# A change to a kernel

A Trainium2 kernel in Tile for eight cores. Each change is traced through the code before it is run; then its result is given, and at the end why.

## The inputs

From the reference program:

~~~python
kernel_name = 'mk_decoder_postln_d1_seqx_r4_1c490b'
~~~

The reference program's inputs, by name, type and shape, before any split over the cores:

~~~text
x: bfloat16 [16, 256, 512]
fside_S2_0: bfloat16 [256]
ctx_2048: bfloat16 [16, 256, 512]
L0_attn_w_norm: bfloat16 [512]
L0_attn_W_in: bfloat16 [2576, 512]
L0_attn_w_conv: bfloat16 [1024, 1, 4]
L0_attn_dt_bias: bfloat16 [16]
L0_attn_A_log: bfloat16 [16]
L0_attn_W_h2i: bfloat16 [1024, 16]
L0_attn_W_out: bfloat16 [512, 1024]
L0_xattn_k: bfloat16 [32, 512]
L0_ffn_W: bfloat16 [512, 512]
L0_ffn_b: bfloat16 [512]
L0_ffn_lora_A: bfloat16 [8, 16, 512]
L0_ffn_lora_B: bfloat16 [8, 512, 16]
L0_ffn_gate_w: bfloat16 [8, 512]
L0_ffn_gate_b: bfloat16 [8]
~~~

## The kernel

This version passes the check below.

~~~python
import numpy as np
import ml_dtypes
import concourse.tile as tile
import concourse.bass as bass
from concourse import mybir
from concourse.libnrt import TRN2_NUM_CORES_PER_NODE, PhysicalAddress, get_dma_mask_from_physical, logical_to_physical_core_id
BF = mybir.dt.bfloat16
F32 = mybir.dt.float32
U16 = mybir.dt.uint16
ALU = mybir.AluOpType
ACT = mybir.ActivationFunctionType
N_CORES = 8
def _gather_plan(node_id_4):
    phys = [logical_to_physical_core_id(lg, node_id_4, trn_type="TRN2") for lg in range(TRN2_NUM_CORES_PER_NODE)]
    plan = {}
    bits = lambda first, rs: sum(get_dma_mask_from_physical(phys[first + r], phys[first]).bit_count() for r in rs)
    for lg, ps in enumerate(phys):
        first = lg - lg % N_CORES
        pd = phys[first]
        total = (bits(first, range(1, 4)), bits(first, range(4, N_CORES)))
        plan[ps] = (lg % N_CORES, pd, get_dma_mask_from_physical(ps, pd), total)
    return plan
def input_shard_spec():
    ax = ("core_a", "core_b", "hbm")
    return {"x": (ax, None, None), "ctx_2048": (ax, None, None)}
def _const_table():
    I = np.eye(128)
    J = I[::-1]
    bo = np.kron(np.eye(8), np.kron(np.ones((8, 8)), np.eye(2)))
    sel16 = np.zeros((128, 256))
    for h in range(16):
        sel16[h, h * 16:(h + 1) * 16] = 1.0
    selx = np.zeros((128, 8, 16))
    for c in range(8):
        selx[:64, c, 2 * c] = 1.0 / 64
        selx[64:, c, 2 * c + 1] = 1.0 / 64
    selT = np.zeros((128, 2, 128))
    for p in range(128):
        for t in range(2):
            selT[p, t, t * 8 + p // 16::32] = 1.0
    t = np.concatenate([I, selx.reshape(128, -1), selT.reshape(128, -1), J, bo, 2 * I, sel16, np.repeat(I, 2, axis=1)], axis=1)
    return t.astype(ml_dtypes.bfloat16)
def kernel(tc, ins, outs):
    nc = tc.nc
    out = outs[0]
    x_d, ctx_d = ins["x"], ins["ctx_2048"]
    tabn = _const_table()
    ncol = tabn.shape[1]
    tab_d = nc.inline_tensor(tabn, name="ctab")
    iota_d = nc.inline_tensor(np.tile(np.arange(8, dtype=np.float32), (128, 1)), name="iota8")
    kpad_d = nc.dram_tensor("kpad", [32, 640], BF)
    import contextlib
    es = contextlib.ExitStack()
    with es:
        wp = es.enter_context(tc.sbuf_pool(name="w", bufs=1))
        ps = es.enter_context(tc.psum_pool(name="ps", bufs=1))
        BUFS = dict(pj=3, cv=2, acc=2, tr=1)
        TAG = dict(pbc="pj", pxi="pj", pz="pj", pdt="pj", pcv="cv", pyi00="acc", pyi02="cv", pyi10="cv", pyi12="pj", pga="cv", pxt="tr", ptx="acc", pc="acc", pr="acc", pw="acc", pwarm="acc", pxm="cv", pgr="cv", py="tr", pdr="cv", pgk="acc",
                   pY="pj", pt4="acc", pt32="cv", pr1="acc", pr2="cv", po="acc", pf="pj")
        def psum(name, dt=F32, shape=(128, 512)):
            t = TAG.get(name, "tr")
            return ps.tile(list(shape), dt, name=name, tag=t, bufs=BUFS[t])
        krev = wp.tile([32, 640], BF, name="krev")
        nc.gpsimd.memset(krev[:], 0.0)
        grow = wp.tile([1, 138], BF, name="grow")
        nc.gpsimd.memset(grow[:], 0.0)
        warm = wp.tile([128, 512], BF, name="warm")
        nc.vector.memset(warm[:], 0.0)
        nc.scalar.preload_act_table_set("natural_log_exp_and_others")
        skip = wp.tile([128, 4], BF, name="skip")
        x_sb = wp.tile([128, 4, 512], BF, name="x_sb")
        def ldx(p):
            for b in range(2):
                nc.sync.dma_start(out=x_sb[b:128:2, 2 * p:2 * p + 2, :], in_=x_d[b, 128 * p:128 * p + 128, :].rearrange("(q t) d -> t q d", q=2))
        tab = wp.tile([128, ncol], BF, name="tab")
        wn = wp.tile([128, 512], BF, name="wn")
        WiT = wp.tile([128, 4, 2576], BF, name="WiT")
        Wi = ins["L0_attn_W_in"]
        def wi(a, n):
            nc.sync.dma_start_transpose(out=WiT[:, :, a:a + n], in_=Wi[a:a + n, :])
        ldx(0)
        ldx(1)
        nc.sync.dma_start(out=wn[:], in_=bass.AP(tensor=ins["L0_attn_w_norm"], offset=0, ap=[[0, 128], [1, 512]]))
        nc.sync.dma_start(out=tab[:, 0:512], in_=tab_d[:, 0:512])
        wi(2048, 528)
        dtb = wp.tile([16, 1], BF, name="dtb")
        nc.gpsimd.dma_start(out=dtb[:], in_=ins["L0_attn_dt_bias"][:].unsqueeze(1))
        alog = wp.tile([128, 2], BF, name="alog")
        for t in range(2):
            nc.gpsimd.dma_start(out=alog[:, t:t + 1], in_=bass.AP(tensor=ins["L0_attn_A_log"], offset=8 * t, ap=[[1, 8], [0, 16], [1, 1]]))
        wcv = wp.tile([128, 8, 4], BF, name="wcv")
        nc.gpsimd.dma_start(out=wcv[:], in_=ins["L0_attn_w_conv"].rearrange("(c p) o k -> p c (o k)", p=128))
        for q in range(4):
            nc.gpsimd.dma_start(out=skip[:, q:q + 1], in_=bass.AP(tensor=ins["fside_S2_0"], offset=64 * q, ap=[[1, 64], [0, 2], [1, 1]]))
        wi(1024, 256)
        wi(1280, 256)
        nc.sync.dma_start(out=tab[:, 512:ncol], in_=tab_d[:, 512:ncol])
        wi(1536, 256)
        wi(1792, 256)
        kraw = wp.tile([32, 512], BF, name="kraw")
        nc.sync.dma_start(out=kraw[:], in_=ins["L0_xattn_k"][:, :])
        wi(0, 512)
        wi(512, 512)
        wh = wp.tile([128, 8, 32], BF, name="wh")
        nc.gpsimd.memset(wh[:, :, 16:32], 0.0)
        nc.sync.dma_start(out=wh[:, :, 0:16], in_=ins["L0_attn_W_h2i"].rearrange("(c p) h -> p c h", p=128))
        ctxi = nc.dram_tensor("ctxi", [512, 512], BF)
        nc.sync.dma_start(out=ctxi.rearrange("(t b) d -> t b d", b=2), in_=ctx_d.rearrange("b t d -> t b d"))
        ctx = wp.tile([128, 4, 512], BF, name="ctx")
        WoT = wp.tile([128, 8, 512], BF, name="WoT")
        nc.sync.dma_start_transpose(out=WoT[:], in_=ins["L0_attn_W_out"][:, :])
        ctxT = wp.tile([128, 4, 512], BF, name="ctxT")
        ctxR = wp.tile([128, 4, 512], BF, name="ctxR")
        ctr = nc.dram_tensor("ctr", [128, 2048], BF)
        ctrev = nc.dram_tensor("ctrev", [128, 2048], BF)
        nc.sync.dma_start_transpose(out=ctxT[:], in_=ctxi[:, :])
        nc.sync.dma_start(out=ctx[:], in_=ctxi.rearrange("(q p) d -> p q d", q=4))
        WfT = wp.tile([128, 4, 512], BF, name="WfT")
        GA = wp.tile([128, 4, 144], BF, name="GA")
        I = tab[:, 0:128]
        SELX = tab[:, 128:256].rearrange("p (c m) -> p c m", c=8)
        SELT = tab[:, 256:512].rearrange("p (c m) -> p c m", c=2)
        J = tab[:, 512:640]
        BO = tab[:, 640:768]
        I2 = tab[:, 768:896]
        SEL16 = tab[0:16, 896:1152]
        IP = tab[:, 1152:1408].rearrange("p (a b) -> p a b", b=2)
        nc.gpsimd.tensor_copy(out=krev[:, 0:512], in_=kraw[:, ::-1])
        nc.sync.dma_start(out=kpad_d[:, :], in_=krev[:])
        tp = es.enter_context(tc.sbuf_pool(name="tp", bufs=3))
        Tg = []
        for g in range(4):
            Tt = tp.tile([128, 8, 512], BF, name="T", tag="T")
            Tg.append(Tt)
            nc.sync.dma_start(out=Tt[:],
                              in_=bass.AP(tensor=kpad_d, offset=g * 8 * 640, ap=[[1, 128], [640, 8], [1, 512]]))
            if g == 0:
                nc.sync.dma_start(out=ctr[:, :], in_=ctxT[:].rearrange("p k t -> p (k t)"))
                nc.sync.dma_start(out=ctrev.rearrange("p (k t) -> k p t", k=4), in_=ctr[::-1, :].rearrange("p (k t) -> k p t", k=4))
            if g == 1:
                nc.sync.dma_start(out=ctxR[:].rearrange("p k t -> p (k t)"), in_=ctrev[:, :])
                nc.sync.dma_start_transpose(out=WfT[:], in_=ins["L0_ffn_W"][:, :])
                nc.sync.dma_start_transpose(out=GA[:, :, 0:128], in_=ins["L0_ffn_lora_A"].rearrange("e r d -> (e r) d"))
                gw = wp.tile([8, 512], BF, name="gw")
                nc.sync.dma_start(out=gw[:], in_=ins["L0_ffn_gate_w"][:, :])
                brow = wp.tile([128, 512], BF, name="brow")
                nc.sync.dma_start(out=brow[:], in_=bass.AP(tensor=ins["L0_ffn_b"], offset=0, ap=[[0, 128], [1, 512]]))
                nc.sync.dma_start(out=grow[:, 128:136], in_=ins["L0_ffn_gate_b"][:].unsqueeze(0))
                lBn = wp.tile([128, 4, 8, 16], BF, name="lBn")
                for t in range(4):
                    nc.sync.dma_start(out=lBn[:, t], in_=ins["L0_ffn_lora_B"][:, t * 128:(t + 1) * 128, :].rearrange("e p r -> p e r"))
                iota = wp.tile([128, 8], F32, name="iota")
                nc.sync.dma_start(out=iota[:], in_=iota_d[:, :])
        ones = wp.tile([1, 128], BF, name="ones")
        nc.vector.memset(ones[:], 1.0)
        pwarm = psum("pwarm")
        for i in range(18):
            nc.tensor.matmul(pwarm[:], warm[:, 0:128], warm[:], start=True, stop=True)
        sp = es.enter_context(tc.sbuf_pool(name="s", bufs=2))
        xnT = wp.tile([128, 4, 2, 2, 128], BF, name="xnT")
        epsr = wp.tile([128, 1], F32, name="epsr")
        nc.vector.memset(epsr[:], 1.1920929e-07)
        def after(a, b):
            tc.add_manual_dep(a.ins, b.ins.name, mybir.DependencyInfo(mybir.DependencyClass.NoSync, mybir.DependencyReason.DATA), reason="order")
        last = {}
        def rms(p):
            ss = sp.tile([128, 2], F32, name="ss")
            pt = psum("ptx", BF, (128, 4, 2, 128))
            xws = []
            for l in range(2):
                junk = sp.tile([128, 512], BF, name="junk", tag="mine0", bufs=1)
                nc.scalar.activation(out=junk[:], in_=x_sb[:, 2 * p + l], func=ACT.Square, accum_out=ss[:, l:l + 1])
                xw = sp.tile([128, 512], BF, name="xw", tag="xx", bufs=4)
                nc.vector.tensor_tensor(out=xw[:], in0=x_sb[:, 2 * p + l], in1=wn[:], op=ALU.mult)
                xws.append(xw)
            lns = sp.tile([128, 2], F32, name="lns")
            nc.scalar.activation(out=lns[:], in_=ss[:], func=ACT.Ln, scale=1.0 / 512, bias=epsr[:])
            rst = sp.tile([128, 2], F32, name="rst")
            last["rms"] = nc.scalar.activation(out=rst[:], in_=lns[:], func=ACT.Exp, scale=-0.5)
            for l in range(2):
                xn = sp.tile([128, 512], BF, name="xn", tag="xx", bufs=4)
                nc.vector.tensor_scalar(out=xn[:], in0=xws[l][:], scalar1=rst[:, l:l + 1], scalar2=None, op0=ALU.mult)
                for kt in range(4):
                    nc.tensor.transpose(pt[:, kt, l], xn[:, kt * 128:(kt + 1) * 128], I)
            nc.vector.tensor_copy(out=xnT[:, :, p], in_=pt[:])
        wcv32 = wp.tile([128, 32], F32, name="wcv32")
        with tc.high_priority():
            rms(0)
        for i in range(4):
            nc.tensor.matmul(pwarm[:], warm[:, 0:128], warm[:], start=True, stop=True)
        rms(1)
        dtb32 = wp.tile([16, 1], F32, name="dtb32")
        nA = wp.tile([128, 2], F32, name="nA")
        dt16 = wp.tile([16, 512], BF, name="dt16")
        dA = wp.tile([128, 2, 2, 128, 2], F32, name="dA")
        def dt_all():
            nc.gpsimd.tensor_copy(out=dtb32[:], in_=dtb[:])
            after(nc.scalar.activation(out=nA[:], in_=alog[:], func=ACT.Exp), last["rms"])
            nc.gpsimd.tensor_scalar(out=nA[:], in0=nA[:], scalar1=-1.0, scalar2=None, op0=ALU.mult)
            pdt = psum("pdt", F32, (128, 512))
            for kt in range(4):
                nc.tensor.matmul(pdt[0:16, :], WiT[:, kt, 2048:2064], xnT[:, kt].rearrange("p a b t -> p (a b t)"), start=(kt == 0), stop=(kt == 3))
            dab = wp.tile([16, 512], F32, name="dab")
            nc.scalar.activation(out=dab[:], in_=pdt[0:16, :], func=ACT.Abs, bias=dtb32[:])
            nc.scalar.activation(out=dab[:], in_=dab[:], func=ACT.Exp, scale=-1.0)
            nc.scalar.activation(out=dab[:], in_=dab[:], func=ACT.Ln, bias=1.0)
            drl = wp.tile([16, 512], F32, name="drl")
            nc.vector.tensor_scalar(out=drl[:], in0=pdt[0:16, :], scalar1=dtb32[:], scalar2=0.0, op0=ALU.add, op1=ALU.max)
            nc.vector.tensor_tensor(out=dt16[:], in0=drl[:], in1=dab[:], op=ALU.add)
            for t in range(2):
                pd = psum("pdr")
                nc.tensor.matmul(pd[:], SEL16[:, t * 128:(t + 1) * 128], dt16[:], start=True, stop=True)
                last["dA"] = nc.scalar.activation(out=dA[:, t].rearrange("p a t b -> p (a t b)"), in_=pd[:], func=ACT.Exp, scale=nA[:, t:t + 1])
        dg = wp.tile([128, 128, 16], BF, name="dg")
        whT = wp.tile([128, 2, 128], BF, name="whT")
        def conv_setup():
            nc.gpsimd.tensor_copy(out=wcv32[:], in_=wcv[:].rearrange("p c k -> p (c k)"))
            wcp = wcv[:, 0:4].rearrange("p c k -> p (c k)").rearrange("p (a b) -> p a b", b=2)
            for h in range(2):
                qs = slice(64 * h, 64 * h + 64)
                nc.vector.tensor_tensor(out=dg[:, qs].rearrange("p m (a b) -> p m a b", b=2), in0=IP[:, qs].unsqueeze(2).broadcast_to([128, 64, 8, 2]),
                                        in1=wcp.unsqueeze(1).broadcast_to([128, 64, 8, 2]), op=ALU.mult)
            pw = psum("pw", BF, (128, 2, 128))
            for c in range(8):
                g = 32 * (c // 2)
                nc.tensor.transpose(pw[g:g + 32, c % 2], wh[:, c], I)
            nc.scalar.copy(out=whT[:], in_=pw[:])
        skip32 = wp.tile([128, 4], F32, name="skip32")
        nc.gpsimd.tensor_copy(out=skip32[:], in_=skip[:])
        BOs = wp.tile([128, 4, 128], BF, name="BOs")
        for q in range(4):
            nc.gpsimd.tensor_scalar(out=BOs[:, q], in0=BO, scalar1=skip32[:, q:q + 1], scalar2=None, op0=ALU.mult)
        lB = wp.tile([128, 512], BF, name="lB")
        lBs = wp.tile([128, 2], BF, name="lBs")
        def hilo(out, in_, shape):
            cp = sp.tile([128, 4, 256], F32, name="cp", bufs=1)
            sm = cp[0:shape[0], 0:shape[1]]
            w = 256
            nc.gpsimd.tensor_tensor(out=sm, in0=in_[:, :, 0:w], in1=in_[:, :, w:2 * w], op=ALU.add)
            while w > 1:
                w //= 2
                nc.gpsimd.tensor_tensor(out=sm[:, :, 0:w], in0=sm[:, :, 0:w], in1=sm[:, :, w:2 * w], op=ALU.add)
            hi, lo = out[:, :, 0:1], out[:, :, 1:2]
            nc.gpsimd.tensor_copy(out=hi, in_=sm[:, :, 0:1])
            nc.gpsimd.tensor_tensor(out=lo, in0=sm[:, :, 0:1], in1=hi, op=ALU.subtract)
        def bias_sum():
            bj = wp.tile([1, 512], BF, name="bj", tag="wn")
            bs = wp.tile([1, 1], F32, name="bs")
            after(nc.scalar.activation(out=bj[:], in_=brow[0:1, :], func=ACT.Copy, accum_out=bs[:]), last["table"])
            nc.gpsimd.tensor_copy(out=grow[:, 136:137], in_=bs[:])
            nc.gpsimd.tensor_tensor(out=grow[:, 137:138], in0=bs[:], in1=grow[:, 136:137], op=ALU.subtract)
        def ffn_setup():
            wd = bass.AP(tensor=WfT[:].tensor, offset=WfT[:].offset, ap=[WfT[:].ap[0], [640, 4], [1, 128]])
            nc.gpsimd.tensor_tensor(out=wd, in0=wd, in1=I.unsqueeze(1).broadcast_to([128, 4, 128]), op=ALU.add)
            hilo(GA[:, :, 136:138], WfT[:], (128, 4))
            pl = psum("pl", BF, (128, 544))
            for kt in range(4):
                nc.tensor.transpose(pl[:, 512 + 8 * kt:520 + 8 * kt], gw[:, kt * 128:(kt + 1) * 128], tab[0:8, 0:8])
            for t in range(4):
                nc.tensor.transpose(pl[:, t * 128:(t + 1) * 128], lBn[:, t].rearrange("p e r -> p (e r)"), I)
            nc.vector.tensor_copy(out=lB[:], in_=pl[:, 0:512])
            hilo(lBs[:].unsqueeze(1), lB[:].unsqueeze(1), (128, 1))
            nc.vector.tensor_copy(out=GA[:, :, 128:136], in_=pl[:, 512:544].rearrange("p (k e) -> p k e", e=8))
        xiS = wp.tile([128, 8, 518], BF, name="xiS")
        nc.gpsimd.memset(xiS[:, :, 0:6], 0.0)
        hst = [wp.tile([128, 2, 128, 2], F32, name=f"hst{p}") for p in range(2)]
        kvp = es.enter_context(tc.sbuf_pool(name="kvp", bufs=1))
        st = es.enter_context(tc.sbuf_pool(name="st", bufs=4))
        eps5 = wp.tile([128, 1], F32, name="eps5")
        nc.vector.memset(eps5[:], 1e-5)
        def ln_bn(pb):
            s6 = st.tile([128, 6], F32, name="s6")
            nc.vector.bn_stats(out=s6[:], in_=pb[:])
            return s6
        def ln_mv(s6):
            mv = st.tile([128, 2], F32, name="mv")
            nc.vector.bn_aggr(out=mv[:], in_=s6[:])
            return mv
        def ln_ng(mv):
            ng = st.tile([128, 1], F32, name="ng")
            nc.vector.tensor_scalar(out=ng[:], in0=mv[:, 0:1], scalar1=-1.0, scalar2=None, op0=ALU.mult)
            return ng
        def ln_nm(ng, rs2):
            nm = st.tile([128, 1], F32, name="nm")
            nc.scalar.activation(out=nm[:], in_=ng[:], func=ACT.Copy, scale=rs2[:])
            return nm
        def ln_stats(pb, act=False):
            mv = ln_mv(ln_bn(pb))
            return mv, ln_ng(mv) if act else None
        def ln_rs(mv):
            rs = st.tile([128, 1], F32, name="rs")
            rs2 = st.tile([128, 1], F32, name="rs2")
            after(nc.scalar.activation(out=rs[:], in_=mv[:, 1:2], func=ACT.Ln, bias=eps5[:]), last["table"])
            nc.scalar.activation(out=rs2[:], in_=rs[:], func=ACT.Exp, scale=-0.5)
            return rs2
        def act_sum(pb, func):
            s = st.tile([128, 1], F32, name="as" + func.name)
            junk = wp.tile([128, 512], BF, name="junk2", tag="wn")
            nc.scalar.activation(out=junk[:], in_=pb[:], func=func, accum_out=s[:])
            return s
        def act_rs(s, ss):
            return list(act_rs_steps(s, ss))[-1]
        def act_rs_steps(s, ss):
            m2 = st.tile([128, 1], F32, name="am2")
            nc.scalar.activation(out=m2[:], in_=s[:], func=ACT.Square, scale=1.0 / 512)
            mn = st.tile([128, 1], F32, name="amn")
            nc.scalar.activation(out=mn[:], in_=s[:], func=ACT.Copy, scale=-1.0 / 512)
            be = st.tile([128, 1], F32, name="abe")
            nc.scalar.activation(out=be[:], in_=m2[:], func=ACT.Identity, scale=-1.0, bias=eps5[:])
            rs = st.tile([128, 1], F32, name="rs")
            rs2 = st.tile([128, 1], F32, name="rs2")
            yield
            nc.scalar.activation(out=rs[:], in_=ss[:], func=ACT.Ln, scale=1.0 / 512, bias=be[:])
            yield
            nc.scalar.activation(out=rs2[:], in_=rs[:], func=ACT.Exp, scale=-0.5)
            yield
            nm = st.tile([128, 1], F32, name="nm")
            nc.scalar.activation(out=nm[:], in_=mn[:], func=ACT.Copy, scale=rs2[:])
            yield rs2, nm
        def ln_out(pb, st2, rs2, dst, split):
            mv, ng = st2
            if split:
                nc.vector.tensor_scalar(out=dst[:, 0:split], in0=pb[:, 0:split], scalar1=mv[:, 0:1], scalar2=rs2[:], op0=ALU.subtract, op1=ALU.mult)
            if split < 512:
                nm = ln_nm(ng, rs2)
                nc.scalar.activation(out=dst[:, split:], in_=pb[:, split:], func=ACT.Identity, scale=rs2[:], bias=nm[:])
        def mamba_a(p):
            xn = xnT[:, :, p].rearrange("p k l t -> p k (l t)")
            BC = []
            for which in range(2):
                pb = psum("pbc", F32, (128, 2, 256))
                for t in range(2):
                    c0 = 2064 + which * 256 + t * 128
                    for kt in range(4):
                        nc.tensor.matmul(pb[:, t], WiT[:, kt, c0:c0 + 128], xn[:, kt], start=(kt == 0), stop=(kt == 3))
                sb = sp.tile([128, 2, 256], BF, name=f"bc{which}")
                (nc.scalar.copy if p == 0 else nc.vector.tensor_copy)(out=sb[:], in_=pb[:])
                BC.append(sb)
            if p == 0:
                dt_all()
                conv_setup()
            pxm = psum("pxm")
            xsl = []
            o0 = 256 * p
            for c2 in range(4):
                pb = psum("pxi", F32, (128, 2, 256))
                for j in range(2):
                    c0 = 1024 + (c2 + 4 * j) * 128
                    for kt in range(4):
                        nc.tensor.matmul(pb[:, j], WiT[:, kt, c0:c0 + 128], xn[:, kt], start=(kt == 0), stop=(kt == 3))
                nc.scalar.copy(out=xiS[:, c2::4, 6 + o0:262 + o0], in_=pb[:])
                xs = sp.tile([128, 2, 256], BF, name="xs", bufs=4)
                xsl.append(xs)
                npe = 1
                pv = psum("pcv", F32, (128, 2, 256))
                for j in range(npe):
                    for k in range(4):
                        nc.tensor.matmul(pv[:, j], dg[:, :, (c2 + 4 * j) * 4 + k], xiS[:, c2 + 4 * j, o0 + 2 * k:o0 + 2 * k + 256], start=(k == 0), stop=(k == 3))
                silus = [nc.scalar.activation(out=xs[:, 0:npe], in_=pv[:, 0:npe], func=ACT.Silu)]
                c = c2 + 4
                win = [xiS[:, c, o0 + 2 * k:o0 + 2 * k + 256] for k in range(4)]
                tap = [wcv32[:, c * 4 + k:c * 4 + k + 1] for k in range(4)]
                ca = wp.tile([128, 256], F32, name="cap", tag="drl") if c2 == 0 else sp.tile([128, 256], F32, name="ca", bufs=3)
                if c2 == 0:
                    cp = sp.tile([128, 4, 256], F32, name="cp", bufs=1)
                    for k in range(4):
                        nc.gpsimd.tensor_scalar(out=cp[:, k], in0=win[k], scalar1=tap[k], scalar2=None, op0=ALU.mult)
                    nc.gpsimd.tensor_tensor(out=cp[:, 0:2], in0=cp[:, 0:2], in1=cp[:, 2:4], op=ALU.add)
                    nc.gpsimd.tensor_tensor(out=ca[:], in0=cp[:, 0], in1=cp[:, 1], op=ALU.add)
                    late = (xs, ca)
                else:
                    nc.vector.tensor_scalar(out=ca[:], in0=win[0], scalar1=tap[0], scalar2=None, op0=ALU.mult)
                    for k in range(1, 4):
                        nc.vector.scalar_tensor_tensor(out=ca[:], in0=win[k], scalar=tap[k], in1=ca[:], op0=ALU.mult, op1=ALU.add)
                    silus.append(nc.scalar.activation(out=xs[:, 1], in_=ca[:], func=ACT.Silu))
                if c2 == 2:
                    silus.append(nc.scalar.activation(out=late[0][:, 1], in_=late[1][:], func=ACT.Silu))
                    after(silus[-1], silus[-2])
                if p == 0:
                    for a in silus:
                        after(a, last["dA"])
            for c in range(8):
                nc.tensor.matmul(pxm[0:16, 0:256], SELX[:, c], xsl[c % 4][:, c // 4], start=(c == 0), stop=(c == 7))
            g16 = sp.tile([16, 256], BF, name="g16")
            nc.vector.tensor_tensor(out=g16[:], in0=pxm[0:16, 0:256], in1=dt16[:, 256 * p:256 * p + 256], op=ALU.mult)
            pgr = psum("pgr", F32, (128, 2, 256))
            for t in range(2):
                nc.tensor.matmul(pgr[:, t], SEL16[:, t * 128:(t + 1) * 128], g16[:], start=True, stop=True)
            u = sp.tile([128, 2, 256], F32, name="u", bufs=1)
            nc.vector.tensor_tensor(out=u[:], in0=pgr[:], in1=BC[0][:], op=ALU.mult)
            for t in range(2):
                for b in range(2):
                    init = 0.0 if p == 0 else hst[0][:, t, 127, b:b + 1]
                    nc.vector.tensor_tensor_scan(out=hst[p][:, t, :, b], data0=dA[:, t, p, :, b], data1=u[:, t].rearrange("p (t b) -> p t b", b=2)[:, :, b],
                                                 initial=init, op0=ALU.mult, op1=ALU.add)
            hc = sp.tile([128, 2, 256], BF, name="hc")
            nc.vector.tensor_tensor(out=hc[:], in0=hst[p][:].rearrange("p a t b -> p a (t b)"), in1=BC[1][:], op=ALU.mult)
            py = psum("py")
            for t in range(2):
                nc.tensor.matmul(py[:, 0:256], SELT[:, t], hc[:, t], start=(t == 0), stop=(t == 1))
            y16 = sp.tile([128, 256], BF, name="y16")
            nc.scalar.copy(out=y16[:], in_=py[:, 0:256])
            return y16
        def mamba_z(p, y16):
            xn = xnT[:, :, p].rearrange("p k l t -> p k (l t)")
            zs = sp.tile([128, 8, 256], BF, name="zs")
            yz = zs
            for c2 in range(4):
                pb = psum("pz", F32, (128, 2, 256))
                for j in range(2):
                    c0 = (c2 * 2 + j) * 128
                    for kt in range(4):
                        nc.tensor.matmul(pb[:, j], WiT[:, kt, c0:c0 + 128], xn[:, kt], start=(kt == 0), stop=(kt == 3))
                a = nc.scalar.activation(out=zs[:, 2 * c2:2 * c2 + 2], in_=pb[:], func=ACT.Silu)
                last.setdefault("silu", []).append(a)
                if p == 0:
                    after(a, last["dA"])
            if p == 1:
                last["table"] = nc.scalar.preload_act_table_set("natural_log_exp_and_others")
                for a in last["silu"]:
                    after(last["table"], a)
            for c4 in range(0, 4, 2):
                pyis = [psum(f"pyi{p}{c4}", F32, (128, 2, 256)) for _ in range(2)]
                for j in range(2):
                    for k in range(2):
                        g = 32 * (c4 + k)
                        nc.tensor.matmul(pyis[k][:, j], whT[g:g + 32, j], y16[g:g + 32], start=True, stop=True, tile_position=(g, 0))
                for k in range(2):
                    cs = slice(2 * (c4 + k), 2 * (c4 + k) + 2)
                    nc.vector.tensor_tensor(out=yz[:, cs], in0=pyis[k][:], in1=zs[:, cs], op=ALU.mult)
            return yz
        def mamba_out(p, yz):
            vs = []
            for l in range(2):
                pr = psum("pr1" if p == 0 else "pr2")
                nc.tensor.matmul(pr[:], I2, x_sb[:, 2 * p + l], start=True, stop=False)
                for c in range(8):
                    nc.tensor.matmul(pr[:], yz[:, c, l * 128:(l + 1) * 128], WoT[:, c], start=False, stop=(c == 7))
                v = sp.tile([128, 512], BF, name=f"v{l}")
                with tc.high_priority() if p == 0 else contextlib.nullcontext():
                    st2 = ln_stats(pr, l != p)
                    ln_out(pr, st2, ln_rs(st2[0]), v, 512 if l == p else 0)
                vs.append(v)
            return vs
        def prep(q, v):
            p, l = q // 2, q % 2
            pt = psum("pvt", BF, (128, 4, 128))
            for kt in range(4):
                nc.tensor.transpose(pt[:, kt], v[:, kt * 128:(kt + 1) * 128], I)
            vT = sp.tile([128, 4, 64, 2], BF, name="vT")
            nc.scalar.copy(out=vT[:].rearrange("p k t b -> p (k t b)"), in_=pt[:].rearrange("p k t -> p (k t)"))
            return vT
        def mkkv(q, vT, kv):
            p, l = q // 2, q % 2
            n = 2 if q == 0 else 1
            w = 8 // n
            for hh in range(n):
                for mb in range(4):
                    hs = slice(w * hh, w * hh + w)
                    i0 = vT[:, mb].rearrange("p (h i) b -> p h i b", i=8)[:, hs].unsqueeze(3).broadcast_to([128, w, 8, 8, 2])
                    i1 = ctxT[:, mb, 128 * q:128 * q + 128].rearrange("p (h j b) -> p h j b", j=8, b=2)[:, hs].unsqueeze(2).broadcast_to([128, w, 8, 8, 2])
                    nc.vector.tensor_tensor(out=kv[:, mb, hs].rearrange("p h (i j b) -> p h i j b", i=8, j=8), in0=i0, in1=i1, op=ALU.mult)
            return kv
        def skip_term(q, v):
            w = sp.tile([128, 512], BF, name="wsk", tag="xx", bufs=4)
            nc.gpsimd.tensor_tensor(out=w[:], in0=v[:], in1=ctx[:, q], op=ALU.mult)
            pg = psum("pgk")
            nc.tensor.matmul(pg[:], BOs[:, q], w[:], start=True, stop=True)
            s = sp.tile([128, 512], BF, name="sk", bufs=4)
            nc.scalar.copy(out=s[:], in_=pg[:])
            nc.gpsimd.tensor_tensor(out=s[:], in0=s[:], in1=ctx[:, q], op=ALU.mult)
            last["pool"] = nc.gpsimd.tensor_tensor(out=s[:], in0=s[:], in1=v[:], op=ALU.add)
            return s
        def conv_mm(q, kv, hg, mid={}):
            Y = sp.tile([128, 4, 4, 128], BF, name="Y")
            for h4 in range(4):
                h = hg * 4 + h4
                py = psum("pY", F32, (128, 4, 128))
                for d in range(4):
                    nc.tensor.matmul(py[:, d:4], Tg[q][:, h, 384 - 128 * d:512 - 128 * d], kv[:, 0:4 - d, h], start=(d == 0), stop=(d == 3))
                nc.scalar.copy(out=Y[:, :, h4], in_=py[:])
                for f in mid.get(h4, ()):
                    f()
            return Y
        def conv_p(q, hg, Y, P, lbs=range(4)):
            p, l = q // 2, q % 2
            for lb in lbs:
                t0 = 128 * q + 64 * hg
                in1 = ctxR[:, lb, t0:t0 + 64].rearrange("p (h i b) -> p h i b", i=8, b=2).unsqueeze(3).broadcast_to([128, 4, 8, 8, 2])
                nc.vector.tensor_tensor(
                    out=P[:, lb, :, 64 * hg:64 * hg + 64].rearrange("p i (h j b) -> p h i j b", h=4, b=2),
                    in0=Y[:, lb].rearrange("p h (i j b) -> p h i j b", i=8, j=8), in1=in1, op=ALU.mult)
        terms = {0: 4, 1: 4, 2: 4, 3: 4}
        def presum(q, P):
            n = 8
            while n > terms[q]:
                n //= 2
                for lb in range(4):
                    e = nc.gpsimd if q < 2 else nc.vector
                    last[f"ps{q}"] = e.tensor_tensor(out=P[:, lb, 0:n], in0=P[:, lb, 0:n], in1=P[:, lb, n:2 * n], op=ALU.add)
        def presum_half(P, hg, lbs=range(4)):
            cs = slice(64 * hg, 64 * hg + 64)
            for lb in lbs:
                nc.vector.tensor_tensor(out=P[:, lb, 0:4, cs], in0=P[:, lb, 0:4, cs], in1=P[:, lb, 4:8, cs], op=ALU.add)
        def isum(q, sv, P, mid={}):
            po = psum("po")
            for lb in range(4):
                for f in mid.get(lb, ()):
                    f()
                for i in range(terms[q]):
                    nc.tensor.matmul(po[:, lb * 128:(lb + 1) * 128], P[:, lb, i], J, start=(lb == 0 and i == 0), stop=False)
            nc.tensor.matmul(po[:], I, sv[:], start=False, stop=True)
            return po
        def ln3(po, st2, rs2, split):
            o = sp.tile([128, 512], BF, name="x3", tag="xx", bufs=4)
            ln_out(po, st2, rs2, o, split)
            return o
        def ffn_tm(q, x3, name=None):
            pt = psum(name or ("pt3" if q < 3 else "pt4"), BF, (128, 4, 128))
            for kt in range(4):
                nc.tensor.transpose(pt[:, kt], x3[:, kt * 128:(kt + 1) * 128], I)
            return pt, [sp.tile([128, 2, 128], BF, name=f"x3T{h}") for h in range(2)]
        def ffn_tc(pt, x3T, h, copy):
            copy(out=x3T[h][:], in_=pt[:, 2 * h:2 * h + 2])
        def ffn_t(q, x3, copy=nc.scalar.copy):
            pt, x3T = ffn_tm(q, x3)
            for h in range(2):
                ffn_tc(pt, x3T, h, copy)
            return x3T
        def ffn_g(x3T):
            pga = psum("pga")
            nc.tensor.matmul(pga[:, 0:138], ones[:], grow[:], start=True, stop=False)
            for kt in range(4):
                nc.tensor.matmul(pga[:, 0:138], x3T[kt // 2][:, kt % 2], GA[:, kt, 0:138], start=False, stop=(kt == 3))
            return pga
        def ffn_b():
            pf = psum("pf")
            nc.tensor.matmul(pf[:], ones[:], brow[0:1, :], start=True, stop=False)
            return pf
        def ffn_w(x3T, pf, kts=range(4)):
            for kt in kts:
                nc.tensor.matmul(pf[:], x3T[kt // 2][:, kt % 2], WfT[:, kt], start=False, stop=False)
            return pf
        def hold(pf, n):
            for _ in range(n):
                nc.tensor.matmul(pf[:], warm[:, 0:128], warm[:], start=False, stop=False)
        plans = [_gather_plan(0), _gather_plan(1)]
        n_arms = TRN2_NUM_CORES_PER_NODE * (1 if plans[0] == plans[1] else 4)
        def slot(q, rank):
            return outg[q][0][:, rank - 1] if rank < 4 else outg[q][1][:, rank - 4]
        def send(q, mine, cc):
            for arm in tc.SwitchCoreId([mybir.EngineType.Pool], n=n_arms):
                rank, pd, mask, total = plans[arm.node_id_4 & 1][arm.pa.phys]
                to = PhysicalAddress.from_phys(pd)
                if rank == 0:
                    if q == 0:
                        cc.wait_entry_barrier(synchronizes=[])
                    for f in range(2):
                        cc.wait_inc(cc.sems[2 * q + f], total[f], acquire=[outg[q][f]])
                else:
                    cc.remote_dma_fused([bass.RemoteDMATransfer(
                        dma_engine_mask=mask, srcs=[mine[:]], dsts=[bass.Dst(slot(q, rank), rid=to.rid, pnc=to.pnc, write_sem=cc.sems[2 * q + rank // 4].sem)],
                        alu_op=bass.HOSTGEN_ALU_COPY)])
        def gate_a(pga, gaps=(), act=None, first=None):
            lg = pga[:, 128:136]
            mx = st.tile([128, 8], F32, name="mx")
            nc.vector.max(out=mx[:], in_=lg)
            th = st.tile([128, 1], F32, name="th")
            nc.scalar.activation(out=th[:], in_=mx[:, 0:1], func=ACT.Exp, scale=-1.0, bias=mx[:, 1:2])
            ix = st.tile([128, 8], U16, name="ix")
            if first:
                first()
            nc.vector.max_index(out=ix[:], in_max=mx[:], in_values=lg)
            for g in gaps[:1]:
                g()
            ixf = st.tile([128, 2], F32, name="ixf")
            nc.vector.tensor_copy(out=ixf[:], in_=ix[:, 0:2])
            for g in gaps[1:]:
                g()
            ln1 = st.tile([128, 1], F32, name="ln1")
            if act:
                next(act)
            nc.scalar.activation(out=ln1[:], in_=th[:], func=ACT.Ln, bias=1.0)
            rc = st.tile([128, 1], F32, name="rc")
            if act:
                next(act)
            nc.scalar.activation(out=rc[:], in_=ln1[:], func=ACT.Exp, scale=-1.0)
            return pga, th, ixf, rc
        def gate_mask2(pga, th, ixf, rc):
            gb = st.tile([128, 8], F32, name="gb")
            nc.vector.tensor_scalar(out=gb[:], in0=iota[:], scalar1=ixf[:, 1:2], scalar2=th[:], op0=ALU.is_equal, op1=ALU.mult)
            return gb
        def gate_mask(gb, pga, th, ixf, rc):
            gs = st.tile([128, 8], F32, name="gs")
            nc.vector.scalar_tensor_tensor(out=gs[:], in0=iota[:], scalar=ixf[:, 0:1], in1=gb[:], op0=ALU.is_equal, op1=ALU.add)
            return gs
        def gate_apply(gs, pga, th, ixf, rc):
            xa = sp.tile([128, 8, 16], BF, name="xa")
            nc.vector.scalar_tensor_tensor(out=xa[:], in0=pga[:, 0:128].rearrange("p (e r) -> p e r", e=8), scalar=rc[:],
                                           in1=gs[:].unsqueeze(2).broadcast_to([128, 8, 16]), op0=ALU.mult, op1=ALU.mult)
            return xa
        def gate_b(*a):
            return gate_apply(gate_mask(gate_mask2(*a), *a), *a)
        def ffn_xt(xa):
            pxt = psum("pxt", BF, (128, 128))
            nc.tensor.transpose(pxt[:], xa[:].rearrange("p e r -> p (e r)"), I)
            xaT = sp.tile([128, 128], BF, name="xaT")
            nc.scalar.copy(out=xaT[:], in_=pxt[:])
            return xaT
        def ffn_xm(xaT, pga):
            nc.tensor.matmul(pga[:, 138:140], xaT[:], lBs[:], start=True, stop=True)
        def mean_act(pga):
            sm = st.tile([128, 4], F32, name="sm")
            mn = st.tile([128, 1], F32, name="amn")
            nc.scalar.activation(out=sm[:], in_=pga[:, 136:140], func=ACT.Copy, scale=-1.0 / 512, accum_out=mn[:])
            m2 = st.tile([128, 1], F32, name="am2")
            nc.scalar.activation(out=m2[:], in_=mn[:], func=ACT.Square)
            be = st.tile([128, 1], F32, name="abe")
            nc.scalar.activation(out=be[:], in_=m2[:], func=ACT.Identity, scale=-1.0, bias=eps5[:])
            return mn, be
        def mean_sum(pga):
            sm = st.tile([128, 1], F32, name="sm1")
            nc.vector.tensor_reduce(out=sm[:], in_=pga[:, 136:140], axis=mybir.AxisListType.X, op=ALU.add)
            return sm
        def mean_be(sm):
            m2 = st.tile([128, 1], F32, name="am2")
            nc.vector.tensor_tensor(out=m2[:], in0=sm[:], in1=sm[:], op=ALU.mult)
            be = st.tile([128, 1], F32, name="abe")
            nc.vector.tensor_scalar(out=be[:], in0=m2[:], scalar1=-1.0 / 512 ** 2, scalar2=1e-5, op0=ALU.mult, op1=ALU.add)
            return be
        def mean(sm):
            mn = st.tile([128, 1], F32, name="amn")
            nc.vector.tensor_scalar(out=mn[:], in0=sm[:], scalar1=1.0 / 512, scalar2=None, op0=ALU.mult)
            return mn
        def sq_rs(ss, be):
            return list(sq_rs_steps(ss, be))[-1]
        def ln_rs_steps(mv):
            rs = st.tile([128, 1], F32, name="rs")
            rs2 = st.tile([128, 1], F32, name="rs2")
            nc.scalar.activation(out=rs[:], in_=mv[:, 1:2], func=ACT.Ln, bias=eps5[:])
            yield rs2
            nc.scalar.activation(out=rs2[:], in_=rs[:], func=ACT.Exp, scale=-0.5)
            yield rs2
        def sq_rs_steps(ss, be):
            rs = st.tile([128, 1], F32, name="rs")
            rs2 = st.tile([128, 1], F32, name="rs2")
            nc.scalar.activation(out=rs[:], in_=ss[:], func=ACT.Ln, scale=1.0 / 512, bias=be[:])
            yield rs2
            nc.scalar.activation(out=rs2[:], in_=rs[:], func=ACT.Exp, scale=-0.5)
            yield rs2
        def ffn_xl(xaT, pf):
            nc.tensor.matmul(pf[:], xaT[:], lB[:], start=False, stop=True)
        def finish(q, pf, st2, rs2, cc, split):
            mine = sp.tile([128, 512], BF, name="mine", tag=f"mine{q % 2}", bufs=1)
            if st2 is None:
                nc.scalar.activation(out=mine[:], in_=pf[:], func=ACT.Identity, scale=rs2[0][:], bias=rs2[1][:])
            else:
                ln_out(pf, st2, rs2, mine, split)
            with tc.high_priority():
                send(q, mine, cc)
            engines = [mybir.EngineType.SP] + [mybir.EngineType.Activation] * (q == 3)
            for arm in tc.SwitchCoreId(engines, n=n_arms):
                if arm.logical % N_CORES == 0:
                    o = out.rearrange("(r b) (q t) d -> q t b r d", b=2, t=64)[q]
                    second = nc.scalar if q == 3 else nc.sync
                    second.dma_start(out=o[:, :, 0], in_=mine[:])
                    for f, rs in ((0, slice(1, 4)), (1, slice(4, 8))):
                        for b in range(2):
                            (second if b else nc.sync).dma_start(out=o[:, b, rs], in_=outg[q][f][b:128:2])
        def newP():
            return kvp.tile([128, 4, 8, 128], BF, name="P", bufs=2)
        def newkv():
            return kvp.tile([128, 4, 8, 128], BF, name="kv", bufs=2)
        ya = mamba_a(0)
        yb = mamba_a(1)
        z0 = mamba_z(0, ya)
        z1 = mamba_z(1, yb)
        bias_sum()
        v0 = mamba_out(0, z0)
        vT0 = prep(0, v0[0])
        vT1 = prep(1, v0[1])
        kv0 = mkkv(0, vT0, newkv())
        v1 = mamba_out(1, z1)
        kv1 = mkkv(1, vT1, newkv())
        sv0 = skip_term(0, v0[0])
        sv1 = skip_term(1, v0[1])
        big = wp.tile([128, 4, 2576], BF, name="big", tag="WiT")
        bigf = big[:].rearrange("p a b -> p (a b)")
        P3t = wp.tile([128, 8, 518], BF, name="P3t", tag="xiS")
        def Pview(f):
            return f.rearrange("p (m i c) -> p m i c", m=4, i=8)
        P2 = Pview(bigf[:, 4096:8192])
        P3 = Pview(P3t[:].rearrange("p a b -> p (a b)")[:, 0:4096])
        with tc.manual_schedule(engines={mybir.EngineType.PE, mybir.EngineType.Activation, mybir.EngineType.DVE}):
            P0, P1 = newP(), newP()
            Y00 = conv_mm(0, kv0, 0)
            Y01 = conv_mm(0, kv0, 1)
            conv_p(0, 0, Y00, P0)
            conv_p(0, 1, Y01, P0)
            vT2 = prep(2, v1[0])
            kv2 = mkkv(2, vT2, newkv())
            sv2 = skip_term(2, v1[0])
            presum(0, P0)
            Y10 = conv_mm(1, kv1, 0)
            vT3 = prep(3, v1[1])
            Y11 = conv_mm(1, kv1, 1)
            conv_p(1, 0, Y10, P1)
            conv_p(1, 1, Y11, P1)
            sv3 = skip_term(3, v1[1])
            presum(1, P1)
            kv3 = mkkv(3, vT3, bigf[:, 0:4096].rearrange("p (m h c) -> p m h c", m=4, h=8))
            tc.hold_ready_signals([list(range(8))], last["ps1"].ins)
            ffn_setup()
            Y20 = conv_mm(2, kv2, 0)
            Y21 = conv_mm(2, kv2, 1)
            conv_p(2, 0, Y20, P2)
            po0 = isum(0, sv0, P0)
            conv_p(2, 1, Y21, P2, range(0, 2))
            l0 = ln_stats(po0)
            rl0 = ln_rs(l0[0])
            conv_p(2, 1, Y21, P2, range(2, 4))
            x30 = ln3(po0, l0, rl0, 512)
            Y30 = conv_mm(3, kv3, 0)
            presum(2, P2)
            t0 = ffn_t(0, x30)
            po1 = isum(1, sv1, P1)
            l1 = ln_stats(po1)
            rl1 = ln_rs(l1[0])
            pga0 = ffn_g(t0)
            pf0 = ffn_w(t0, ffn_b())
            a0 = gate_a(pga0)
            x31 = ln3(po1, l1, rl1, 512)
            conv_p(3, 0, Y30, P3)
            presum_half(P3, 0)
            X = {}
            Y31 = conv_mm(3, kv3, 1, {2: [lambda: X.update(t1=ffn_t(1, x31))]})
            t1 = X["t1"]
            g0 = gate_b(*a0)
            outg = []
            for q in range(3):
                og = [tp.tile([128, 4, 512], BF, name="og", tag="T") if q == 0 else kvp.tile([128, 4, 512], BF, name="og", tag="kv" if q == 1 else "P", bufs=2) for _ in range(2)]
                outg.append((og[0][:, 0:3], og[1][:]))
            outg.append((bigf[:, 8192:9728].rearrange("p (r d) -> p r d", r=3), dg[:].rearrange("p a b -> p (a b)").rearrange("p (r d) -> p r d", r=4)))
            with tc.collective(replica_groups=[list(range(8))], shared_outs=[o for og in outg for o in og], sems=8) as cc:
                def keep(name, steps):
                    for v in steps:
                        X[name] = v
                        yield
                def mul(lb):
                    return lambda: conv_p(3, 1, Y31, P3, [lb])
                pre = [lambda lb=lb: presum_half(P3, 1, [lb]) for lb in range(4)]
                xts = []
                po2 = isum(2, sv2, P2, {2: [lambda: xts.append(ffn_xt(g0))]})
                xt0 = xts[0]
                ffn_xm(xt0, pga0)
                ffn_xl(xt0, pf0)
                mul(0)()
                mul(1)()
                pga1 = ffn_g(t1)
                mn0, be0 = mean_act(pga0)
                rs0 = keep("rs0", sq_rs_steps(act_sum(pf0, ACT.Square), be0))
                s6 = ln_bn(po2)
                pre[0]()
                l2 = ln_mv(s6)
                pre[1]()
                ng2 = ln_ng(l2)
                rl2 = ln_rs_steps(l2)
                next(rl2)
                next(rs0)
                rl2 = next(rl2)
                pf1 = ffn_w(t1, ffn_b())
                def nm_gap():
                    yield X.update(r=next(rs0))
                    yield X.update(nl2=ln_nm(ng2, rl2), nm0=ln_nm(mn0, X["rs0"]))
                a1 = gate_a(pga1, [mul(3), pre[2]], nm_gap(), mul(2))
                x32 = sp.tile([128, 512], BF, name="x3", tag="xx", bufs=4)
                nc.scalar.activation(out=x32[:], in_=po2[:], func=ACT.Identity, scale=rl2[:], bias=X["nl2"][:])
                finish(0, pf0, None, (X["rs0"], X["nm0"]), cc, 0)
                gb1 = gate_mask2(*a1)
                pre[3]()
                gs1 = gate_mask(gb1, *a1)
                g1 = gate_apply(gs1, *a1)
                po3 = isum(3, sv3, P3)
                xt1 = ffn_xt(g1)
                pt, t2 = ffn_tm(2, x32, "pt32")
                ffn_tc(pt, t2, 0, nc.scalar.copy)
                ffn_tc(pt, t2, 1, nc.scalar.copy)
                l3 = ln_mv(ln_bn(po3))
                rl3 = ln_rs(l3)
                pf2 = ffn_b()
                ffn_xm(xt1, pga1)
                ffn_xl(xt1, pf1)
                pga2 = ffn_g(t2)
                x33 = ln3(po3, (l3, None), rl3, 512)
                ss1 = act_sum(pf1, ACT.Square)
                mn1, be1 = mean_act(pga1)
                pf2 = ffn_w(t2, pf2, range(0, 2))
                pt, t3 = ffn_tm(3, x33)
                rs1 = keep("rs1", sq_rs_steps(ss1, be1))
                a2 = gate_a(pga2, [lambda: ffn_tc(pt, t3, 0, nc.vector.tensor_copy), lambda: ffn_tc(pt, t3, 1, nc.vector.tensor_copy)], rs1)
                pf2 = ffn_w(t2, pf2, range(2, 4))
                pga3 = ffn_g(t3)
                rs1 = X["rs1"]
                nm1 = ln_nm(mn1, rs1)
                g2 = gate_b(*a2)
                finish(1, pf1, None, (rs1, nm1), cc, 0)
                xt2 = ffn_xt(g2)
                pf3 = ffn_b()
                ffn_xm(xt2, pga2)
                ffn_xl(xt2, pf2)
                a3 = gate_a(pga3)
                ss2 = act_sum(pf2, ACT.Square)
                ffn_w(t3, pf3)
                gb3 = gate_mask2(*a3)
                sm2 = mean_sum(pga2)
                gs3 = gate_mask(gb3, *a3)
                be2 = mean_be(sm2)
                g3 = gate_apply(gs3, *a3)
                mn2 = mean(sm2)
                rs2 = sq_rs(ss2, be2)
                xt3 = ffn_xt(g3)
                ffn_xm(xt3, pga3)
                ffn_xl(xt3, pf3)
                finish(2, pf2, (mn2, None), rs2, cc, 512)
                ss3 = act_sum(pf3, ACT.Square)
                sm3 = mean_sum(pga3)
                be3 = mean_be(sm3)
                mn3 = mean(sm3)
                finish(3, pf3, (mn3, None), sq_rs(ss3, be3), cc, 512)
~~~

## The check

Each version is built for the chip and then run in the instruction-level simulator with its race detector on. The run must end, and the outputs must be finite and agree with the reference within bounds. A version can fail by a data race, a semaphore race, a deadlock, NaN or inf, wrong values, a read of memory that it has not written, or a refusal by the build. The simulator fills memory that was never written with NaN and refuses most reads of bytes that still belong to an earlier tile. Tile gives a tile its slot at its first write; tiles of one tag take their slots in the order in which the code first writes them, while other ready work may be reordered; a deadlock over slots is found when the kernel is built. The race detector takes semaphore waits and drains, with what follows from them, as order. Queue order serves between TensorE's matmuls and transposes, except in the row-tile case below; on another engine it does not order a compute instruction's write after an earlier compute instruction's read, whatever the distance. It also counts as data races, when nothing orders them, two engines on one PSUM bank and 32-partition quadrant, reads included; two matmuls from different row tiles of one tiling mode into one bank and quadrant; and two Pool instructions in which different Q7 cores both read or both write the same 16 partitions, the cores being counted from each operand's start partition. A wait on an engine's compute instruction covers its earlier compute instructions. Most reads of SBUF or PSUM bytes last written under another tensor's name are refused, padding included.

## Change 1, to the kernel above

~~~diff
--- before.py
+++ after.py
@@ -628,9 +628,9 @@
             be = st.tile([128, 1], F32, name="abe")
             nc.vector.tensor_scalar(out=be[:], in0=m2[:], scalar1=-1.0 / 512 ** 2, scalar2=1e-5, op0=ALU.mult, op1=ALU.add)
             return be
-        def mean(sm):
+        def mean(sm, sign=1):
             mn = st.tile([128, 1], F32, name="amn")
-            nc.vector.tensor_scalar(out=mn[:], in0=sm[:], scalar1=1.0 / 512, scalar2=None, op0=ALU.mult)
+            nc.vector.tensor_scalar(out=mn[:], in0=sm[:], scalar1=sign / 512, scalar2=None, op0=ALU.mult)
             return mn
         def sq_rs(ss, be):
             return list(sq_rs_steps(ss, be))[-1]
@@ -791,19 +791,25 @@
                 ffn_xm(xt1, pga1)
                 ffn_xl(xt1, pf1)
                 pga2 = ffn_g(t2)
+                sm1 = mean_sum(pga1)
+                be1 = mean_be(sm1)
+                mn1 = mean(sm1, -1)
                 x33 = ln3(po3, (l3, None), rl3, 512)
                 ss1 = act_sum(pf1, ACT.Square)
-                mn1, be1 = mean_act(pga1)
                 pf2 = ffn_w(t2, pf2, range(0, 2))
                 pt, t3 = ffn_tm(3, x33)
-                rs1 = keep("rs1", sq_rs_steps(ss1, be1))
-                a2 = gate_a(pga2, [lambda: ffn_tc(pt, t3, 0, nc.vector.tensor_copy), lambda: ffn_tc(pt, t3, 1, nc.vector.tensor_copy)], rs1)
+                rs1 = sq_rs(ss1, be1)
+                def fin1():
+                    yield X.update(nm1=ln_nm(mn1, rs1))
+                    yield finish(1, pf1, None, (rs1, X["nm1"]), cc, 0)
+                a2 = gate_a(pga2, [], fin1())
                 pf2 = ffn_w(t2, pf2, range(2, 4))
                 pga3 = ffn_g(t3)
-                rs1 = X["rs1"]
-                nm1 = ln_nm(mn1, rs1)
-                g2 = gate_b(*a2)
-                finish(1, pf1, None, (rs1, nm1), cc, 0)
+                gb2 = gate_mask2(*a2)
+                ffn_tc(pt, t3, 0, nc.vector.tensor_copy)
+                ffn_tc(pt, t3, 1, nc.vector.tensor_copy)
+                gs2 = gate_mask(gb2, *a2)
+                g2 = gate_apply(gs2, *a2)
                 xt2 = ffn_xt(g2)
                 pf3 = ffn_b()
                 ffn_xm(xt2, pga2)
~~~

### Trace

1. The hunks, in order.
 - `mean` gains `sign=1`; its scalar becomes `sign / 512`.
 - Before `x33`, three helper calls on DVE are added: `mean_sum` on `pga1` columns 136:140 (tag `cv`), then `mean_be` and `mean(sm1, -1)` on its result `sm1`. They use `st` tags `sm1`, `am2`, `abe`, `amn`.
 - `mean_act(pga1)` on ACT is removed.
 - `keep("rs1", ...)` becomes `rs1 = sq_rs(ss1, be1)`, so Ln and Exp are issued at once.
 - `fin1` is a generator. Its first step writes `nm1`; its second calls `finish(1, ...)` with tile `mine` (tag `mine1`), a remote send and an output DMA.
 - `gate_a(pga2, [], fin1())` loses its two gap lambdas, which were the DVE copies `pt` -> `t3[0]`, `t3[1]`.
 - `gate_b(*a2)` is split into `gate_mask2`, the two copies, `gate_mask` and `gate_apply`. The lines `pf2 = ffn_w(...)` and `pga3 = ffn_g(t3)` remain where they were, ahead of the split.

2. `mean` with a sign. The old `mean_act` gave `mn` as the accumulated sum of `pga[:,136:140]` times -1/512, so mn = -S/512. The new one gives S * (-1/512). Does the variance term agree? Old: be = 1e-5 - (S/512)^2. New: m2 = S*S, be = -S^2/512^2 + 1e-5, which is equal. `ln_nm(mn1, rs1)` then gives -mean*rs, the bias that the Identity activation in `finish` needs with `st2 is None`. The calls `mean(sm2)` and `mean(sm3)` keep sign 1, for the subtract in `ln_out`. The values are right.

3. Operand legality of `mean_sum(pga1)`. It is a DVE `tensor_reduce` with a single PSUM input, fp32, and an SBUF output. The Trainium skill's PSUM page allows VectorE at most one tensor input from PSUM, and there is one. The writers of columns 136:140 are `ffn_g(t1)` for 136:138 and `ffn_xm(xt1, pga1)` for 138:140. Both precede the read in the code, so the bytes are written.

4. Does the earlier DVE read make a cycle under `tc.manual_schedule`? `mean_sum(pga1)` waits for PE's `ffn_xm(xt1, pga1)`, which needs `xt1`, copied by ACT after PE's transpose of `g1`. `g1` is earlier on DVE. On PE `ffn_xm` stands after `ffn_b()` and before `pga2`, none of which needs `x33`. `x33` on DVE now follows `mn1`, and its consumer `ffn_tm(3, x33)` comes later on PE. All the edges point forward.

5. `fin1` inside `gate_a`. `if act: next(act)` is met twice: before `ln1` and before `rc`. The first `next` runs `X.update(nm1=...)`. The second evaluates `finish(1, pf1, None, (rs1, X["nm1"]), cc, 0)` before it yields, so `finish` really is issued. `rs1` is already a tile, because `sq_rs` lists both yields and takes the last, `rs2`. `gaps` is an empty list, and `gaps[:1]` and `gaps[1:]` iterate zero times. Sends keep the order q=0, 1, 2, 3, and `cc.sems[2]` and `cc.sems[3]` still belong to q=1. There is no trouble in this place.

6. `mine` for q=1 has tag `mine1`, bufs 1. Its only other tenant is q=3, far later. `pf1` has its last matmul in `ffn_xl(xt1, pf1)` (`stop=True`), before both `act_sum` and `finish`. That also closes.

7. The moved copies. Who writes `t3`, and who reads it first? `ffn_tm(3, x33)` returns `pt, [sp.tile(... name=f"x3T{h}") for h in range(2)]`: two tiles requested but not written. The only writer is `ffn_tc`: `copy(out=x3T[h][:], in_=pt[:, 2*h:2*h+2])`.

 Before the change, both writes were made inside `gate_a`, as `gaps[0]` after `max_index` and `gaps[1]` after the `ixf` copy. `gate_a` returned before `pga3 = ffn_g(t3)`.

 After the change the issue order is:
 - `a2 = gate_a(pga2, [], fin1())`, with no copy in it;
 - `pf2 = ffn_w(t2, pf2, range(2, 4))`;
 - `pga3 = ffn_g(t3)`;
 - `gb2 = gate_mask2(*a2)`;
 - `ffn_tc(pt, t3, 0, ...)`, then `ffn_tc(pt, t3, 1, ...)`.

8. Is `ffn_g` deferred in some way? No: its body calls `nc.tensor.matmul` directly. One matmul on `ones` and `grow` comes first, then kt = 0..3. kt=0 reads `x3T[0][:, 0]`, kt=1 reads `x3T[0][:, 1]`, kt=2 reads `x3T[1][:, 0]` and kt=3 reads `x3T[1][:, 1]`. All four are recorded while neither tile of `t3` has a single write recorded.

9. Can the tracked dependencies rescue it? Dependencies are taken from the access history in code order. At `ffn_g(t3)` there is no earlier write of `t3`, so no read-after-write edge to the copies can arise. The later copies become writes after a read. So `ffn_g(t3)` is not moved behind them. No printed line adds a manual dependency from the copies to this matmul.

10. What would those bytes hold? Tags `x3T0` and `x3T1` have 2 slots each. Users in order are t0, t1, t2, t3, so t0 takes slot 0, t1 slot 1, t2 slot 0 and t3 slot 1. A slot is given at the first write, and that write, the DVE copy, comes after the read. The bytes at slot 1 were last written as `t1`'s tile, the transposed x3 of q=1. Reading them under `t3`'s name is a read of another tile's data, which is refused. Had they passed, `pga3` would hold q=1 gate values and q=3 would be wrong, but the refusal comes earlier.

11. Could this surface as a deadlock instead? PE's `ffn_g(t3)` would have to wait for a write of `t3` or for a slot that only the later copy obtains. The printed lines show no wait for an absent writer. The nearer reading is a read with no preceding write.

12. The remaining places. `ffn_w(t3, pf3)` comes after the copies and is fine. `pt` (tag `acc`) is written by `ffn_tm` and read by the copies, in order. `gate_mask(gb2, *a2)` and `gate_apply(gs2, *a2)` are the pieces of `gate_b` with the same arguments. `pga3` (tag `cv`, 2 slots) can follow `pga1`, whose readers `g1` and `mean_sum` lie earlier.

13. Weighing. One fault stands: `pga3 = ffn_g(t3)` is issued before either `ffn_tc` has written `t3`. It holds on every schedule, since code order fixes the read first. The forecast is a refused read of unwritten or foreign tile data; a build-time refusal or a stuck slot are the lesser alternatives for the same cause.

Verdict before the run: it reads memory that it has not written, or goes out of bounds (chance of passing: 3 in 100).

### Result

The version read memory that it had not written, or went out of bounds.

~~~text
concourse.bass_interp.WorkerFailure: Worker process crashed during simulation: 1 (exit code 1), 2 (exit code 1), 3 (exit code 1), 4 (exit code 1), 5 (exit code 1), 6 (exit code 1), 7 (exit code 1), 8 (exit code 1)
Worker 1 raised RuntimeError: Attempt to read data for sbuf tensor x3T0_2433 (id: 228) accessed memory that's potentially conflicting with
- x3T0_1284 (line 522, id: 176)
(The other workers' errors are in this exception's `raised`, and on stderr.)
~~~

## Trying a fix

Steps 7 to 10 found this fault. The tile refused, x3T0_2433, is `t3[0]`, read by `pga3 = ffn_g(t3)`; x3T0_1284 is an earlier tile of tag `x3T0` still owning the bytes. A repair must put both `ffn_tc` writes before that call.

~~~diff
--- before.py
+++ after.py
@@ -805,8 +805,8 @@
                 a2 = gate_a(pga2, [], fin1())
                 pf2 = ffn_w(t2, pf2, range(2, 4))
-                pga3 = ffn_g(t3)
                 gb2 = gate_mask2(*a2)
                 ffn_tc(pt, t3, 0, nc.vector.tensor_copy)
                 ffn_tc(pt, t3, 1, nc.vector.tensor_copy)
+                pga3 = ffn_g(t3)
                 gs2 = gate_mask(gb2, *a2)
                 g2 = gate_apply(gs2, *a2)
~~~

Each `t3` tile is now written by DVE before PE reads it, so Tile records the dependency. The DVE order is unchanged, and PE still issues `ffn_g(t3)` before the transpose of `g2`. No other `cv` tile is first written in between, so the slot order stands. The copies wait only for `pt`, transposed earlier. The untested remainder is `finish(1, ...)` inside `gate_a`; its edges point forward, leaving a small risk. Chance of passing: 93 in 100.

The patched version passed the check.

The run confirms that the read is now ordered after both copies; the patched version was not run on a chip. The patch cures the fault and gives up no part of the change. The forecast's "The copies wait only for `pt`" is false: if `t3` reuses the slots of `t1`, as step 10 has it, they also wait for the reads by `ffn_g(t1)` and `ffn_w(t1, ...)`, issued earlier.

## Why change 1 failed

The rule that decides the case is from the stated check: most reads of bytes that still belong to an earlier tile are refused, and this matmul's read of `t3` is one of them. The passing kernel used the same `ffn_g(t3)` line, protected because both copies ran as `gaps` inside `gate_a`, ahead of it.

On a chip the result could be wrong too: with no read-after-write edge, and the copies ordered after the read, TensorE would read the older tile, giving block 3 wrong gate values (not run).

The trace in hindsight. The forecast before the first run was right, and by the real cause. Steps 7 to 10 decided it. Step 10's choice of `t1` as owner is an inference from the alternation of two slots; the message names an earlier `x3T0` tile without saying which of `t0` to `t2` it is. Step 11 left a deadlock open; the result settles that the build completed and the read was refused in simulation. The pass of the patched version, which keeps the new mean and `fin1` lines, supports the closings of steps 2 to 6 in the simulator only.

To carry over. When copies passed as callbacks into a helper are moved out of it, list every reader of their destination tiles and check in code order that each still comes after the copies.
